# A change to a kernel

A Trainium2 kernel in Tile. Each change is traced through the code before it is run; then its result is given, and at the end why.

## The inputs

The reference program's inputs, by name, type and shape:

~~~text
x: float32 [4, 512, 512]
ctx_2048: float32 [4, 64, 512]
itok_Sx4_0_63: int32 [512, 4]
g_xattn: float32 [2]
g_ffn: float32 [2]
L0_xattn_desc_router: float32 [64, 512]
L0_xattn_W_q: float32 [512, 512]
L0_xattn_b_q: float32 [512]
L0_ffn_gate_w: float32 [32, 512]
L0_ffn_bias: float32 [32]
L0_ffn_w_gate: float32 [32, 256, 512]
L0_ffn_w_up: float32 [32, 256, 512]
L0_ffn_w_down: float32 [32, 512, 256]
L0_ffn_sg: float32 [256, 512]
L0_ffn_su: float32 [256, 512]
L0_ffn_sd: float32 [512, 256]
L1_ffn_router_w: float32 [8, 512]
L1_ffn_gate_w: float32 [8, 512, 352]
L1_ffn_up_w: float32 [8, 512, 352]
L1_ffn_down_w: float32 [8, 352, 512]
L1_ffn_s_gate_w: float32 [512, 704]
L1_ffn_s_gate_b: float32 [704]
L1_ffn_s_up_w: float32 [512, 704]
L1_ffn_s_up_b: float32 [704]
L1_ffn_s_down_w: float32 [704, 512]
L1_ffn_s_down_b: float32 [512]
~~~

## The kernel

This version passes the check below. Parts that the changes do not touch are left out, as marked.

~~~python
import math
from contextlib import ExitStack
import concourse.bass as bass
import concourse.tile as tile
from concourse import mybir
from concourse._compat import with_exitstack
from concourse.masks import make_identity
F32 = mybir.dt.float32
I32 = mybir.dt.int32
BF16 = mybir.dt.bfloat16
AF = mybir.ActivationFunctionType
ALU = mybir.AluOpType
AX = mybir.AxisListType
PSUM = bass.MemoryType.PSUM
DRAM = bass.MemoryType.DRAM
P = 128
B, S, D = 4, 512, 512
T = B * S
NT = T // P
TB = S // P
DC = D // P
N = 64
KSET = 4
HEADS = 16
HD = D // HEADS
E0, K0, I0, CAP = 32, 6, 256, 192
SCALE0 = 1.5
LIMIT0 = 10.0
HC = CAP - P
NT2 = 3 * E0 // 2
YS = 2 * CAP + 1
NS = E0 // 2 * YS
E1, I1 = 8, 352
NT4 = (2 * T + E1 * (P - 1)) // P
NTS = 2 * T // P + E1 // 2
ALL = 9
FETCH = [K0] * ALL + [5, 4, 3, 3, 3, 2, 2]
NROW = 9
ORDER = """
s*4 e3 s e3 s*2 e3 s e3 s*3 e2 s e3 k e2 e3 s*4 e3 s n0 e2 n0 s*2 e2 s n0 e3 t0 n0 t0 n0 s e2 s t0 s e2 t0 s*3 k s q
s e2 s*5 d0 a0 d0 e2 s a0 s a1 a0 s*5 d0 s*2 d0 s d0*2 a1 s*2 l0 n1 a0 n1*3 d0 t1*3 a0 d0 n1 t1 l0 a1 s l0 l1 a1 d1
a1 s a0 s a1 s n3*2 d1 l1 d1 s n3 s*2 d1 l1 t3 n3 s*2 d0 d1 d0 n3 s*2 t3 s*2 t3 s*2 r0 t3 d1 r0 s*3 n2*2 d1 n2 d3 t2
d1 d3 t2 d1 n2*2 t2*2 l3 l2 d2 r0 l3 l2 d1 d2 l3 d2 l2 d2 r1 p d2 r1 p d2 p r1 p d3*2 p*3 r1 d2 r0 d2 p d3 d2 p d2
d3 p d3 w d3*2 w d3 p
"""
FIRST_ORDER = """
j*4 z*2 c0*2 j*2 z c0 j b0 j c0 z c1*3 b0 c1 x0 z x1 j f0*2 j f1 f0 m0 f1*2 m0 m1 m0 m1 j m1 c2 n0 h0 c2*2 j c2
j h0 c2 b1 c2 h0 c2*2 t0*3 i0 t0 j n1 i1*2 x2 b1 i1 h1 t1*2 f2 t1*2 f2*2 g0*2 m2*5 r0 n2 r0 e1 r0 e1 r0 h2*3 e1
h2*5 t2*5 r0 t2*3 g1 e1 g1 r1 e1 r1*2 e0 r1 e0*2 e1*2 o e0 o*3 e0 o e1 o*2 e0 o e0 r1 e0
"""
NYK = 7
NAHEAD = 19
SUMS = """
3 7 0 4 8 3 7 0 4 8 3 7 0 4 8 3 7 0 4 12 8 0 12 4 8 8 0 4 12 7 15 11 1 7 3 11 3 11 15 1 13 13 13 9 9 5 1 9 9 1 5
5 9 5 5 1 5 1 6 2 10 6 6 6 2 6 14 2 2 2 14 10 10 2 10 6
"""
NW = 3
NW0 = 4
WROW = 2 * DC * I1
FROM = 43
IS = [2 * P + P // 2, 3 * P]
GROUPS = [[TB * b + g for b in range(B)] for g in range(TB)]
EARLY = 2
PLACE = {t: (g, j) for g, ts in enumerate(GROUPS) for j, t in enumerate(ts)}
EPS = 1e-5
BIG = 3.0e38
SENT = -3.3e38
HIT = 3.3e38
EXP = [1.000000032258689, 0.4999999419164143, 0.16666430800008777, 0.041668004726484326,
       0.008374195651311374, 0.0013843606757282282]
ATANH = [2.0000000079251326, 0.6666631453227477, 0.4002491838338203, 0.2796046659571802,
         0.28179035143824765]
@with_exitstack
def flamingo_gated(
    ctx: ExitStack,
    tc: tile.TileContext,
    x, xT, ctxs, kblk, vblk, itok, g_xattn, g_ffn,
    descT, w_q, b_q,
    gate0T, bias0, wgu0, wd0, wsgu0, wsd0,
    gate1T, wgu1, wd1, wsgu1a, wsgu1b, wsd1, sgb1, sub1, sdb1,
    out,
):
    nc = tc.nc
    V, A, G, PE = nc.vector, nc.scalar, nc.gpsimd, nc.tensor
    const = ctx.enter_context(tc.tile_pool(name="const", bufs=1))
    dram = ctx.enter_context(tc.tile_pool(name="dram", bufs=1, space=DRAM))
    sm = ctx.enter_context(tc.tile_pool(name="sm", bufs=2))
    work = ctx.enter_context(tc.tile_pool(name="work", bufs=2))
    ps_t = ctx.enter_context(tc.tile_pool(name="ps_t", bufs=2, space=PSUM))
    ps = ctx.enter_context(tc.tile_pool(name="ps", bufs=2, space=PSUM))
    h_dram = dram.tile([T, D + E0], F32, name="h_dram")
    y_dram = dram.tile([NS + P, D], F32, name="y_dram")
    cnt_dram = dram.tile([(NT + 1) * E0, P], F32, name="cnt_dram")
    h4_dram = dram.tile([T, D], F32, name="h4_dram")
    y4_dram = dram.tile([2 * T, D], F32, name="y4_dram")
    xs = [const.tile([P, D], F32, name=f"x{t}") for t in range(NT)]
    lnT = [const.tile([P, DC, S], F32, name=f"lnT{g}") for g in range(B)]
    descT_sb = const.tile([P, DC, N], F32, name="descT_sb")
    nc.sync.dma_start(out=descT_sb, in_=descT)
    wq_sb = []
    for ec in range(DC):
        wq = work.tile([P, D], F32, name=f"wq{ec}", tag="row", bufs=NROW)
        nc.sync.dma_start(out=wq, in_=w_q[ec * P : (ec + 1) * P, :])
        wq_sb.append(wq)
    bq_sb = const.tile([P, DC], F32, name="bq_sb")
    nc.sync.dma_start(out=bq_sb, in_=b_q)
    itok_sb = const.tile([P, TB, KSET], I32, name="itok_sb")
    nc.sync.dma_start(out=itok_sb, in_=itok.rearrange("(s p) k -> p s k", p=P))
    for h in range(2):
        nc.scalar.dma_start(out=lnT[h], in_=xT[h])
    gx = const.tile([P, 2], F32, name="gx")
    nc.scalar.dma_start(out=gx, in_=g_xattn.partition_broadcast(P))
    gf = const.tile([P, 2], F32, name="gf")
    nc.scalar.dma_start(out=gf, in_=g_ffn.partition_broadcast(P))
    ctx_sb = const.tile([P, B // 2, D], F32, name="ctx_sb")
    gate0_sb = const.tile([P, DC, E0], F32, name="gate0_sb")
    bias0_sb = const.tile([P, E0], F32, name="bias0_sb")
    gate1_sb = const.tile([P, DC, E1], F32, name="gate1_sb")
    for g in range(B):
        if g == 2:
            for h in range(2):
                nc.sync.dma_start(out=lnT[g + h], in_=xT[g + h])
        for t in GROUPS[g]:
            nc.sync.dma_start(out=xs[t], in_=x[t * P : (t + 1) * P, :])
        if g == 0:
            nc.sync.dma_start(out=ctx_sb, in_=ctxs.rearrange("(k r) n d -> (r n) k d", r=2))
        if g == 1:
            nc.sync.dma_start(out=gate0_sb, in_=gate0T)
            nc.sync.dma_start(out=bias0_sb, in_=bias0.partition_broadcast(P))
    nc.sync.dma_start(out=gate1_sb, in_=gate1T)
    A.activation(gx, gx, AF.Tanh)
    A.activation(gf, gf, AF.Tanh)
    ident = const.tile([P, P], F32, name="ident")
    make_identity(nc, ident)
    ones = const.tile([P, P], F32, name="ones")
    V.memset(ones, 1.0)
    tri = const.tile([P, P], F32, name="tri")
    G.affine_select(
        out=tri, in_=ones, compare_op=ALU.is_gt, fill=0.0, base=0,
        pattern=[[1, P]], channel_multiplier=-1,
    )
    inv_n = const.tile([P, P], F32, name="inv_n")
    V.memset(inv_n, 1.0 / N)
    tokid = const.tile([P, NT], I32, name="tokid")
    G.iota(tokid, pattern=[[P, NT]], base=0, channel_multiplier=1)
    tok1 = const.tile([P, NT], F32, name="tok1")
    G.tensor_scalar(tok1, tokid, 1.0, None, ALU.add)
    scope12 = ExitStack()
    sm12 = scope12.enter_context(tc.tile_pool(name="sm12", bufs=1))
    tri1 = sm12.tile([P, P], F32, name="tri1")
    G.tensor_tensor(tri1, tri, ident, ALU.add)
    ident2 = sm12.tile([P, N], F32, name="ident2")
    G.tensor_tensor(ident2, ident[:, :N], ident[:, N:], ALU.add)
    iota_i = sm12.tile([P, N], I32, name="iota_i")
    G.iota(iota_i, pattern=[[1, N]], base=0, channel_multiplier=0)
    iota_f = sm12.tile([P, N], F32, name="iota_f")
    G.tensor_copy(iota_f, iota_i)
    NQ = NT2 // 3
    slot_no = const.tile([P, NQ, 3], F32, name="slot_no")
# ... lines 160 to 164 left out
    odd = const.tile([P, NQ, 3], F32, name="odd")
# ... lines 166 to 168 left out
    expert_i = sm12.tile([P, NQ, 3], I32, name="expert_i")
    G.iota(expert_i, pattern=[[2, NQ], [0, 3]], base=0, channel_multiplier=0)
    expert = const.tile([P, NQ, 3], F32, name="expert")
    G.tensor_copy(expert, expert_i)
    G.tensor_tensor(expert, expert, odd, ALU.add)
    neg4e = const.tile([P, NQ, 3], F32, name="neg4e")
    G.tensor_scalar(neg4e, expert, -float(P // E0), None, ALU.mult)
    zrow_i = sm12.tile([P, NQ, 2], I32, name="zrow_i")
    G.iota(zrow_i, pattern=[[-YS, NQ], [-2 * CAP, 2]], base=NS, channel_multiplier=1)
    zrow = sm12.tile([P, NQ, 2], F32, name="zrow")
    G.tensor_copy(zrow, zrow_i)
    way = sm12.tile([P, NQ, 2], F32, name="way")
    G.memset(way, -1.0)
    G.memset(way[:, :, 1], 1.0)
    wall = const.tile([P, NW, WROW + 3 * D], F32, name="wall")
# ... lines 184 to 187 left out
    def rsqrt_near(y, w, a):
        q = w[1]
        V.tensor_scalar(y.bitcast(I32), a.bitcast(I32), -0.5, 1597463007.0, ALU.mult, ALU.add)
        V.tensor_tensor(w[0], y, y, ALU.mult)
        V.tensor_tensor(w[0], w[0], a, ALU.mult)
        V.tensor_scalar(q, w[0], 0.375, -1.25, ALU.mult, ALU.add)
        V.tensor_tensor(q, q, w[0], ALU.mult)
        V.scalar_tensor_tensor(y, q, 1.875, y, ALU.add, ALU.mult)
    def rsqrt(a, n, tag):
        y = sm.tile([P, n], F32, name=f"rs_{tag}", tag=f"rs_{n}")
        w = sm.tile([P, 2, n], F32, name=f"rw_{tag}", tag=f"rw_{n}")
        rsqrt_near(y, (w[:, 0], w[:, 1]), a)
        w = w[:, 0]
        V.tensor_tensor(w, y, y, ALU.mult)
        V.scalar_tensor_tensor(w, w, -0.5, a, ALU.mult, ALU.mult)
        V.scalar_tensor_tensor(y, w, 1.5, y, ALU.add, ALU.mult)
        return y
    def rsqrt_beside(a, n, tag, scale=1.0):
        y = sm.tile([P, n], F32, name=f"rs_{tag}", tag=f"rs_{n}")
        w = sm.tile([P, 2, n], F32, name=f"rw_{tag}", tag=f"rw_{n}")
# ... lines 208 to 220 left out
    def exp_parts(e, c, m, q):
        magic = 12582912.0
        V.tensor_scalar(c, c, -87.0, None, ALU.max)
        V.tensor_scalar(m, c, 1.4426950408889634, magic, ALU.mult, ALU.add)
        V.tensor_scalar(m, m, magic, None, ALU.subtract)
        V.scalar_tensor_tensor(c, m, -0.693359375, c, ALU.mult, ALU.add)
        V.scalar_tensor_tensor(c, m, 2.12194440e-4, c, ALU.mult, ALU.add)
        V.tensor_scalar(q, c, EXP[-1], None, ALU.mult)
        for a in EXP[-2::-1]:
            V.scalar_tensor_tensor(q, q, a, c, ALU.add, ALU.mult)
        V.tensor_scalar(c.bitcast(I32), m, 127.0, 8388608.0, ALU.add, ALU.mult)
        V.scalar_tensor_tensor(e, q, 1.0, c, ALU.add, ALU.mult)
    def exp_neg(e, a, n, tag):
        m = sm.tile([P, n], F32, name=f"em_{tag}", tag=f"em_{tag}")
        q = sm.tile([P, n], F32, name=f"eq_{tag}", tag=f"eq_{tag}")
        exp_parts(e, a, m, q)
    def transposed(dst, src, name, part=slice(0, P)):
        pt = ps_t.tile([P, DC, P], F32, name=name, tag="pt")
        for c in range(DC):
            PE.transpose(pt[:, c, :], src[:, c * P : (c + 1) * P], ident)
        A.copy(dst, pt[:, :, part])
    def top_picks(s, k, width, v8, rep, mr):
        n = s.shape[1]
        for j in range(n):
            V.max(out=v8[:, j, :], in_=s[:, j, :width])
        V.tensor_copy(rep[:, :, :k], v8[:, :, :k])
        for j in range(n):
            V.match_replace(
                out=mr[:, j, :], in_to_replace=rep[:, j, :], in_values=s[:, j, :], imm_value=HIT
            )
    before = ExitStack()
    ENG = mybir.EngineType
    before.enter_context(tc.manual_schedule(engines={ENG.PE, ENG.DVE, ENG.Activation, ENG.Pool}))
    inv_sqrt_d = 1.0 / math.sqrt(D)
    NP = 2 * TB
    def tiles2(p):
        return [GROUPS[2 * p + a][k] for k in range(B) for a in range(2)]
    zero = work.tile([P, D], F32, name="zero", tag="row", bufs=NROW)
    G.memset(zero, 0.0)
    full = sm12.tile([E0, P], F32, name="full")
# ... lines 261 to 264 left out
    chain = sm12.tile([P, 7, NP * E0], F32, name="chain")
    flat = chain.rearrange("p a n -> p (a n)")
    itok_f = sm12.tile([P, TB, KSET], F32, name="itok_f")
    G.tensor_copy(itok_f, itok_sb)
    mask, bm = chain[:, 0, :].rearrange("p (g n) -> p g n", n=N), sm12.tile([P, TB, N], F32, name="bm")
# ... lines 270 to 277 left out
    mT = sm12.tile([P, DC, N], F32, name="mT")
    lim = const.tile([P, 2], F32, name="lim")
    def means1():
        pm = ps.tile([P, D], F32, name="pm", tag="g")
# ... lines 282 to 287 left out
        pb = ps.tile([1, N], F32, name="pb", tag="u")
# ... lines 289 to 293 left out
        msum = sm12.tile([P, 1], F32, name="msum")
        mrow = work.tile([P, D], F32, name="mrow", tag="sg")
# ... lines 296 to 298 left out
        bq_desc = sm12.tile([1, N], F32, name="bq_desc")
        V.tensor_copy(bq_desc, pb)
        yield
        pmt = ps.tile([P, DC + 1, N], F32, name="pmt", tag="u")
# ... lines 303 to 319 left out
    s1 = sm12.tile([P, NP, N + 6], F32, name="s1")
    G.memset(s1[:, :, N:], SENT)
    v1, rep1 = [sm12.tile([P, NP, 8], F32, name=n) for n in ("v1", "rep1")]
    G.memset(rep1, SENT)
    PARTS = [[0], [1], [2, 3]]
    stats1, scores1, wa1, gates1, roots1 = {}, {}, {}, {}, {}
    def tiles1(u):
        return [t for g in PARTS[u] for t in GROUPS[g]]
    def look1(u):
        n = len(tiles1(u))
        s6 = sm12.tile([P, n, 6], F32, name=f"s61_{u}", tag=f"s61_{u}")
        mv = stats1[u] = sm12.tile([P, n, 2], F32, name=f"mv1_{u}", tag=f"mv1_{u}")
        for j, t in enumerate(tiles1(u)):
            V.bn_stats(s6[:, j, :], xs[t])
            V.bn_aggr(mv[:, j, :], s6[:, j, :])
            yield
    def root1(u):
        n = len(tiles1(u))
        va = sm12.tile([P, n], F32, name=f"va1_{u}", tag=f"va1_{u}")
        G.tensor_scalar(va, stats1[u][:, :, 1], EPS, None, ALU.add)
        roots1[u] = rsqrt_beside(va, n, f"a{u}", inv_sqrt_d)
        yield
    def score1(p):
        pss = ps.tile([P, S], F32, name=f"pss{p}", tag="g")
# ... lines 344 to 350 left out
        sT = work.tile([P, S], F32, name=f"sT{p}", tag="sg")
        A.copy(sT, pss)
        scores1[p] = ps_t.tile([P, B, 2 * N], F32, name=f"pst{p}", tag="pt")
# ... lines 354 to 356 left out
    def pick1(u):
        na = len(PARTS[u])
        n = B * na
        a = sm12.tile([P, 2, n], F32, name=f"a1_{u}", tag="a1", bufs=2)
# ... lines 361 to 364 left out
        sv = s.rearrange("p (a k) n -> p a k n", a=na)[:, :, :, :N]
        p, a0 = divmod(PARTS[u][0], 2)
        V.tensor_tensor(
            sv, scores1[p].rearrange("p k (a n) -> p a k n", n=N)[:, a0 : a0 + na],
            rs.rearrange("p (a k) -> p a k", a=na)[:, :, :, None].to_broadcast([P, na, B, N]), ALU.mult,
        )
# ... lines 371 to 382 left out
        wa = wa1[u] = sm12.tile([P, n, N], F32, name=f"wa{u}", tag=f"wa{n}")
# ... lines 384 to 388 left out
    norms2 = [sm12.tile([P, 5, NP], F32, name=f"n2_{p}") for p in range(2)]
    def mix1(u):
# ... lines 391 to 393 left out
        pw = ps_t.tile([P, na, 2, P], F32, name=f"pw{u}", tag="pt")
# ... lines 395 to 398 left out
        wT = work.tile([P, 2, 2, P], F32, name=f"wT{u}", tag="xnT", bufs=3)
        A.copy(wT[:, :na], pw)
        yield
        def sums(kk, a):
            for r in range(2):
                k = 2 * kk + r
                j, i = B * a + k, 2 * k + off + a
                t = tiles1(u)[j]
                po = ps.tile([P, D], F32, name=f"po1_{t}", tag="ou"[(kk * na + a) % 2])
                h = slice(r * N, (r + 1) * N)
                PE.matmul(po, lhsT=wT[h, a, kk, :], rhs=ctx_sb[h, kk, :], start=True, stop=True)
                V.scalar_tensor_tensor(
                    xs[t], po, gates1[u][:, j : j + 1], xs[t], ALU.mult, ALU.add, accum_out=a5[:, 4, i : i + 1]
                )
        def means(c):
            V.tensor_scalar(a5[:, 0, c], a5[:, 4, c], -1.0 / D, None, ALU.mult)
        def squares(i):
            t = tiles2(p)[i]
            sq = work.tile([P, S], F32, name=f"sq{t}", tag="sg")
            A.activation(sq, xs[t], AF.Square, bias=a5[:, 0, i : i + 1], accum_out=a5[:, 1, i : i + 1])
# ... lines 419 to 427 left out
    def cols(t):
        g, j = PLACE[t]
        return lnT[g][:, :, j * P : (j + 1) * P]
    def columns(u):
        off = PARTS[u][0] % 2
        return slice(0, NP) if len(PARTS[u]) == 2 else slice(off, NP, 2)
    scale2 = {}
    def norm2(u):
        n = len(tiles1(u))
        a5 = norms2[PARTS[u][0] // 2]
        nm, ss, va, nb, _ = [a5[:, j, columns(u)] for j in range(5)]
        G.tensor_scalar(va, ss, 1.0 / D, EPS, ALU.mult, ALU.add)
        rs = rsqrt_beside(va, n, f"b{u}")
        G.tensor_tensor(nb, nm, rs, ALU.mult)
        scale2[u] = rs, nb
        yield
    def order2(u):
        return tiles2(1) if len(PARTS[u]) == 2 else tiles1(u)
    hs = {}
    ways = {}
    def rows2_(u):
        rs, nb = scale2[u]
        for j, t in enumerate(order2(u)):
            h = hs[t] = work.tile([P, D], F32, name=f"h{t}", tag="row", bufs=NROW)
            if ways[u] == "A":
                A.activation(h, xs[t], AF.Identity, bias=nb[:, j : j + 1], scale=rs[:, j : j + 1])
            else:
                V.tensor_scalar(h, xs[t], rs[:, j : j + 1], nb[:, j : j + 1], ALU.mult, ALU.add)
            nc.sync.dma_start(out=h_dram[t * P : (t + 1) * P, :D], in_=h)
            yield
    def turn2(u):
        for t in order2(u):
            transposed(cols(t), hs.pop(t), f"pth{t}")
            yield
    class Way:
        def __init__(self, steps, where, key, value):
            self.steps, self.where, self.key, self.value = steps, where, key, value
        def __next__(self):
            self.where[self.key] = self.value
            return next(self.steps)
    lgs = {}
    def logits2(p):
        pl = ps.tile([P, S], F32, name=f"pl{p}", tag="u")
# ... lines 471 to 477 left out
        lT = work.tile([P, S], F32, name=f"lT{p}", tag="sg")
        A.copy(lT[: 2 * E0, :], pl[: 2 * E0, :])
        plt = ps_t.tile([P, B, 2 * E0], F32, name=f"plt{p}", tag="pt")
        for k in range(B):
            PE.transpose(plt[:, k, :], lT[: 2 * E0, k * P : (k + 1) * P], ident[: 2 * E0, : 2 * E0])
        lgs[p] = sm12.tile([P, NP * E0], F32, name=f"lg{p}", tag="lg", bufs=2)
        A.copy(lgs[p], plt.rearrange("p k e -> p (k e)"))
        yield
    s2 = sm12.tile([P, NP, E0 + 2], F32, name="s2")
    G.memset(s2[:, :, E0:], SENT)
    v2, rep2 = [sm12.tile([P, NP, 8], F32, name=n) for n in ("v2", "rep2")]
    G.memset(rep2, SENT)
    sel2 = sm12.tile([P, B, TB, E0], F32, name="sel2")
    rows2 = sm12.tile([P, B, TB, E0], F32, name="rows2")
    G.memset(rows2[:, :, 0, :], 0.0)
    def gate2(p):
# ... lines 494 to 529 left out
        r = sm12.tile([P, NP], F32, name=f"r2_{p}", tag="r2")
# ... lines 531 to 533 left out
        wts = sm12.tile([P, B, 2, E0], F32, name=f"wts{p}", tag="wts")
# ... lines 535 to 541 left out
    def load_w0(w, wgu_d, wd_d):
        wgu = wbuf0[w % NW0][:, : 2 * DC * I0].rearrange("p (c i) -> p c i", c=DC)
        wd = wbuf0[w % NW0][:, 2 * DC * I0 :].rearrange("p (c d) -> p c d", d=D)
        nc.sync.dma_start(out=wgu, in_=wgu_d)
        nc.sync.dma_start(out=wd, in_=wd_d)
        return wgu, wd
    adds = {}
    def shared0(g, wgu, wd):
        it = work.tile([P, I0 // P, S], F32, name=f"it0s_{g}", tag="it")
        for ic in range(I0 // P):
            pg = ps.tile([P, S], F32, name=f"pg0s_{g}_{ic}", tag="g")
            pu = ps.tile([P, S], F32, name=f"pu0s_{g}_{ic}", tag="u")
# ... lines 554 to 560 left out
            sg = work.tile([P, 512], F32, name=f"sg0s_{g}_{ic}", tag="sg")
# ... lines 562 to 565 left out
        for j, t in enumerate(GROUPS[g]):
            po = ps.tile([P, D], F32, name=f"po0s_{t}", tag="o")
# ... lines 568 to 580 left out
    def run(steps):
        for _ in steps:
            pass
    def filler():
        while True:
            pj = ps_t.tile([P, DC, P], F32, name="pj", tag="pt")
            for c in range(DC):
                PE.matmul(pj[:, c, :], lhsT=ones, rhs=ones, start=True, stop=True)
            yield
    def in_steps(order, does):
        does = does | {"j": filler()}
        for what in order.split():
            what, _, n = what.partition("*")
            for _ in range(int(n or 1)):
                next(does[what])
        for what, steps in does.items():
            assert what == "j" or next(steps, steps) is steps, what
    upto = sm12.tile([P, B + 1, E0], F32, name="upto")
    G.memset(upto[:, 0, :], 0.0)
    row_sum = sm12.tile([P, B, E0], F32, name="row_sum")
    look2 = const.tile([P, NT2], I32, name="look2")
    tok2 = const.tile([P, NT2], F32, name="tok2")
    slots2 = slot_no.rearrange("p q r -> p (q r)")
    get2 = const.tile([P, NT2], I32, name="get2")
    rows_of = const.tile([P, NT, 8], I32, name="rows_of")
# ... lines 606 to 609 left out
    def count2():
# ... lines 611 to 615 left out
        pcnt = ps.tile([P, B, P], F32, name="pcnt", tag="u")
# ... lines 617 to 619 left out
        ptot = ps.tile([P, NT, E0], F32, name="ptot", tag="g")
# ... lines 621 to 623 left out
        counts = work.tile([P, B, P], F32, name="counts", tag="row", bufs=NROW)
# ... lines 625 to 633 left out
        ppos = ps.tile([P, NT, E0], F32, name="ppos", tag="o")
# ... lines 635 to 638 left out
        in_tile = sm12.tile([P, 2, E0], F32, name="in_tile")
# ... lines 640 to 648 left out
        lookf = sm12.tile([P, NQ, 3], F32, name="lookf")
# ... lines 650 to 686 left out
    def views4(w):
        wgu = wbuf[w % NW][:, :WROW].rearrange("p (a c i) -> p a c i", a=2, c=DC)
        return wgu, wbuf[w % NW][:, WROW:].rearrange("p (c d) -> p c d", d=D)
    chunks = [(0, P), (P, P), (2 * P, I1 - 2 * P)]
    def views_s4(u, w):
        gu, d = wbuf[w % NW][:, : 2 * DC * IS[u]], wbuf[w % NW][:, 2 * DC * IS[u] :]
        return gu.rearrange("p (a c i) -> p a c i", a=2, c=DC), d[:, : (3 - u) * D].rearrange("p (c d) -> p c d", d=D)
    def load_shared4(u, w, queue=nc.sync):
        wgu, wd = views_s4(u, w)
        queue.dma_start(out=wgu, in_=(wsgu1a, wsgu1b)[u])
        queue.dma_start(out=wd[:, 0:2, :], in_=wsd1[u * IS[0] :, :][: 2 * P, :].rearrange("(c p) d -> p c d", p=P))
        if u == 0:
            for h in range(2):
                queue.dma_start(out=wd[h * N : (h + 1) * N, 2, :], in_=wsd1[2 * P : IS[0], :])
# ... lines 701 to 703 left out
    def parts0(i):
        q, r = divmod(i, 3)
        if r == 1:
            return [(slice(0, HC), 2 * q), (slice(HC, P), 2 * q + 1)]
        return [(slice(0, P), 2 * q + r // 2)]
    def weights0(e):
        weights[e] = load_w0(1 + e, wgu0[e], wd0[e])
    FIND = [range(i, i + 1) for i in range(4)] + [range(i, i + 4) for i in range(4, NT2, 4)]
    found = {}
    def find0(k):
        if k < 4:
            found[k] = work.tile([P, 1, P], F32, name=f"found{k}", tag="row", bufs=NROW)
        else:
            found[k] = work.tile([P, 4, P], F32, name=f"found{k}", tag="xn")
# ... lines 718 to 727 left out
    def count0(k):
        c, n, f = slice(FIND[k][0], FIND[k][-1] + 1), len(FIND[k]), found.pop(k)
        V.tensor_tensor(f[:, :n], f[:, :n], slots2[:, c, None].to_broadcast([P, n, P]), ALU.is_le)
        tok = tok2[:, c]
        ct = sm.tile([P, 4], F32, name=f"ct{k}", tag="ct")
        V.tensor_reduce(ct[:, :n], f[:, :n], AX.X, ALU.add)
        V.tensor_tensor(tok, tok, ct[:, :n], ALU.add)
        V.tensor_scalar(get2[:, c], tok, float(T - 1), None, ALU.min)
    def get0(i):
        rows0[i] = work.tile([P, D + E0], F32, name=f"xb{i}", tag="row", bufs=NROW)
        G.indirect_dma_start(
            out=rows0[i],
            out_offset=None,
            in_=h_dram[:, :],
            in_offset=bass.IndirectOffsetOnAxis(ap=get2[:, i : i + 1], axis=0),
            bounds_check=T - 1,
            oob_is_err=False,
        )
    xbTs = [lnT[q][:, :, : 3 * P] for q in range(2)]
    H0 = P + HC
    def in0(i):
        q, r = divmod(i, 3)
        xb = rows0.pop(i)
        transposed(xbTs[q % 2][:, :, r * P : (r + 1) * P], xb, f"ptb{i}")
        share[i] = sm.tile([P, 1], F32, name=f"share{i}", tag="share", bufs=8)
        for p_, e in parts0(i):
            V.tensor_copy(share[i][p_, :], xb[p_, D + e : D + e + 1])
    def up0(e):
        q, s_ = divmod(e, 2)
        x_ = xbTs[q % 2][:, :, s_ * H0 : (s_ + 1) * H0]
        two = [ps.tile([P, 2, H0], F32, name=f"{n}{e}", tag=n) for n in "gu"]
# ... lines 759 to 765 left out
        sg = work.tile([P, 2, H0], F32, name=f"sgb{e}", tag="sg")
        A.activation(sg, two[0], AF.Silu)
        its[e] = work.tile([P, 2, H0], F32, name=f"itb{e}", tag="it")
        V.tensor_tensor(its[e], two[1], sg, ALU.mult)
    def down0(i):
        po = ps.tile([P, D], F32, name=f"pob{i}", tag="o")
# ... lines 772 to 779 left out
        y = work.tile([P, D], F32, name=f"y{i}", tag="row", bufs=NROW)
        V.tensor_scalar(y, po, share.pop(i), None, ALU.mult)
        return y
    def mean3(b):
        pmn = ps.tile([P, D], F32, name=f"pmn{b}", tag="o")
        h = slice(b % 2 * N, (b % 2 + 1) * N)
        PE.matmul(pmn, lhsT=inv_n[h, :], rhs=ctx_sb[h, b // 2, :], start=True, stop=True)
        for t in range(b * TB, (b + 1) * TB):
            n = N if t % TB == TB - 1 else P
            V.scalar_tensor_tensor(xs[t][:n, :], pmn[:n, :], gx[:n, 1:2], xs[t][:n, :], ALU.mult, ALU.add)
# ... lines 790 to 802 left out
    k2 = sm12.tile([P, NT, 8], F32, name="k2")
# ... lines 804 to 806 left out
    some = [t for t in range(NT) if FETCH[t] < K0]
    over = sm12.tile([P, len(some)], F32, name="over")
    for j, t in enumerate(some):
        V.tensor_scalar(over[:, j : j + 1], k2[:, t, FETCH[t] : FETCH[t] + 1], 0.0, None, ALU.is_gt)
    beyond = const.tile([P, 1], I32, name="beyond")
# ... lines 812 to 823 left out
    def late(i, n):
        if i >= FROM:
            for _ in range(min(n, len(todo) - NASK + NAHEAD)):
                if len(coming) == NYK - 1:
                    add4()
                ask4(i)
    def after0(i):
# ... lines 831 to 852 left out
        if i == 17:
            pov = ps.tile([P, len(some)], F32, name="pov", tag="o")
            PE.matmul(pov, lhsT=ones, rhs=over, start=True, stop=True)
            n_over = sm12.tile([P, 1], F32, name="n_over")
# ... lines 857 to 882 left out
    c4 = ctx.enter_context(tc.tile_pool(name="c4", bufs=1))
    sm4 = ctx.enter_context(tc.tile_pool(name="sm4", bufs=2))
    scope3 = ExitStack()
    between = scope3.enter_context(tc.tile_pool(name="between", bufs=1))
    TURN = [0, 1, 3, 2]
    T2 = 2 * TB
    s4, mr4 = [[c4.tile([P, T2, E1 + 6], F32, name=f"{n}_{i}") for i in range(2)] for n in ("s4", "mr4")]
    v84, rep4 = [[c4.tile([P, T2, 8], F32, name=f"{n}_{i}") for i in range(2)] for n in ("v84", "rep4")]
    sel4 = [c4.tile([P, T2, E1], F32, name=f"sel4_{i}") for i in range(2)]
# ... lines 892 to 894 left out
    prior4 = c4.tile([P, NT + 1, E1], F32, name="prior4")
    G.memset(prior4[:, 0, :], 0.0)
    base_i = c4.tile([P, E1], I32, name="base_i")
    G.iota(base_i, pattern=[[-T, E1]], base=E1 * T, channel_multiplier=0)
    base4 = c4.tile([P, E1], F32, name="base4")
    G.tensor_copy(base4, base_i)
    block4 = c4.tile([P, NT, 2], F32, name="block4")
    block_i = c4.tile([P, NT, 2], I32, name="block_i")
# ... lines 903 to 910 left out
    share4 = c4.tile([P, NT, 2], F32, name="share4")
    past = c4.tile([P, NT4, E1 - 1], F32, name="past")
    neg_i = past.rearrange("p i e -> p (i e)")[:, :P].bitcast(I32)
    G.iota(neg_i, pattern=[[-1, P]], base=-1, channel_multiplier=0)
    neg_p = c4.tile([P, P], F32, name="neg_p")
    G.tensor_copy(neg_p, neg_i)
    cmask = c4.tile([P, N], F32, name="cmask")
# ... lines 918 to 922 left out
    gate1p = c4.tile([P, DC, 32], F32, name="gate1p")
    G.memset(gate1p, 0.0)
    G.tensor_copy(gate1p[:, :, :E1], gate1_sb)
    fold = c4.tile([P, E1], F32, name="fold")
# ... lines 927 to 929 left out
    tile_i = c4.tile([P, NT4], I32, name="tile_i")
# ... lines 931 to 935 left out
    tile_f, tile_r, same = [c4.tile([P, NT4], F32, name=n) for n in ("tile_f", "tile_r", "same")]
# ... lines 937 to 939 left out
    part_f = c4.tile([P, 1], F32, name="part_f")
    G.tensor_copy(part_f, tokid[:, 0:1])
    stats4 = [c4.tile([P, 3, TB], F32, name=f"st4_{g}") for g in range(B)]
    def look4(t):
        g, j = PLACE[t]
        V.tensor_scalar(stats4[g][:, 1, j : j + 1], stats4[g][:, 0, j : j + 1], -1.0 / D, None, ALU.mult)
        sq = work.tile([P, D], F32, name=f"sq4_{t}", tag="xn")
        A.activation(
            sq, xs[t], AF.Square, bias=stats4[g][:, 1, j : j + 1], accum_out=stats4[g][:, 2, j : j + 1]
        )
    def fetch(t, k, pool, tag, bufs, rows=NS + P):
        yk = pool.tile([P, D], F32, name=f"yk{t}_{k}", tag=tag, bufs=bufs)
        G.indirect_dma_start(
            out=yk,
            out_offset=None,
            in_=y_dram[:rows, :],
            in_offset=bass.IndirectOffsetOnAxis(ap=rows_of[:, t, k : k + 1], axis=0),
            bounds_check=rows - 1,
            oob_is_err=False,
        )
        return yk
    def open_after(i):
        q, r = divmod(i, 3)
        return 2 * (NQ - 1 - q) + (2, 1, 0)[r]
# ... lines 964 to 968 left out
    NASK = len(todo)
    def ask4(i):
        if todo and (i == NT2 - 1 or len(todo) > NASK - NAHEAD):
            t, k = todo.pop(0)
            rows = NS + P
            assert i == NT2 - 1 or t < ALL and ready[k] <= i
            if t < ALL:
                q, r = divmod(ready[k], 3)
                rows = q * YS + (P, 2 * P + 1, YS)[r]
            coming.append((t, k, fetch(t, k, between, "yk", NYK, rows)))
    def add4():
        t, k, yk = coming.pop(0)
        g, j = PLACE[t]
        if k < FETCH[t] - 1:
            V.tensor_tensor(xs[t], xs[t], yk, ALU.add)
        else:
            V.scalar_tensor_tensor(
                xs[t], xs[t], 1.0, yk, ALU.mult, ALU.add, accum_out=stats4[g][:, 0, j : j + 1]
            )
            look4(t)
    def sums4():
        while coming:
            add4()
            ask4(NT2 - 1)
            yield
    def scales4(g, tag):
        a = sm4.tile([P, 2, TB], F32, name=f"va4_{tag}", tag="va4", bufs=3)
        V.tensor_scalar(a[:, 0, :], stats4[g][:, 2, :], 1.0 / D, EPS, ALU.mult, ALU.add)
        rs = rsqrt(a[:, 0, :], TB, f"ln4_{tag}")
        V.tensor_tensor(a[:, 1, :], stats4[g][:, 1, :], rs, ALU.mult)
        return rs, a[:, 1, :]
    rows4n = {}
    def norm4(g):
        rs, nb = scales4(g, f"d{g}")
        for j, t in enumerate(GROUPS[g]):
            yield
            rows4n[t] = work.tile([P, D], F32, name=f"xn4_{t}", tag="row", bufs=NROW)
            A.activation(rows4n[t], xs[t], AF.Identity, bias=nb[:, j : j + 1], scale=rs[:, j : j + 1])
            nc.sync.dma_start(out=h4_dram[t * P : (t + 1) * P, :], in_=rows4n[t])
        yield
    def turn_in4(g):
        for t in GROUPS[g]:
            transposed(cols(t), rows4n.pop(t), f"pt4_{t}")
            yield
    def logits4(g):
        pl = ps.tile([P, S], F32, name=f"pl4_{g}", tag="u")
        for c in range(DC):
            PE.matmul(pl[32 * c : 32 * c + 32, :], lhsT=gate1p[:, c, :], rhs=lnT[g][:, c, :], start=True, stop=True)
        lT = work.tile([P, S], F32, name=f"lT4_{g}", tag="xn")
        A.copy(lT, pl)
        yield
        pl = ps_t.tile([P, TB, E1], F32, name=f"plt4_{g}", tag="pt")
# ... lines 1021 to 1037 left out
    def places4(i):
        pos = ps.tile([P, T2, E1], F32, name=f"pos4_{i}", tag="u")
        PE.matmul(pos, lhsT=tri, rhs=sel4[i], start=True, stop=False)
        PE.matmul(pos, lhsT=ones, rhs=prior4[:, i * T2 : (i + 1) * T2, :], start=False, stop=True)
        return pos
    keys4, k84, column4, hots = {}, {}, {}, {}
    def route4(i):
# ... lines 1045 to 1055 left out
        col = column4[i] = c4.tile([P, T2, 2], F32, name=f"col4_{i}")
        row = c4.tile([P, T2, 2], F32, name=f"row4_{i}")
# ... lines 1058 to 1061 left out
        yield
        assert not todo
        row = row.rearrange("p t k -> p (t k)")
        hots[i] = []
        for j in range(2):
            hot = between.tile([P, 8, P], BF16, name=f"hot{i}_{j}", tag="yk", bufs=NYK)
            V.tensor_tensor(
                hot, neg_p[:, None, :].to_broadcast([P, 8, P]),
                row[:, 8 * j : 8 * j + 8, None].to_broadcast([P, 8, P]), ALU.is_equal,
            )
            hots[i].append(hot)
            yield
    def shares4(i):
        s, v8, sel, key, k8 = s4[i], v84[i], sel4[i], keys4[i], k84[i]
        p = sm4.tile([P, T2, E1], F32, name=f"p4_{i}", tag="p4", bufs=1)
        a = sm4.tile([P, T2, E1], F32, name=f"a4_{i}", tag="a4", bufs=1)
        V.tensor_tensor(a, s[:, :, :E1], v8[:, :, 0:1].to_broadcast([P, T2, E1]), ALU.subtract)
        exp_neg(p.rearrange("p t e -> p (t e)"), a.rearrange("p t e -> p (t e)"), T2 * E1, "d")
        yield
        V.tensor_tensor(p, p, sel, ALU.mult)
        r = sm4.tile([P, T2], F32, name=f"r4_{i}", tag="r4")
        V.tensor_reduce(r, p, AX.X, ALU.add)
        V.reciprocal(r, r)
        V.tensor_scalar(r, r, gf[:, 1:2], None, ALU.mult)
        V.tensor_tensor(p, p, r[:, :, None].to_broadcast([P, T2, E1]), ALU.mult)
        yield
        for k in range(2):
            V.tensor_tensor(a, key, k8[:, :, k : k + 1].to_broadcast([P, T2, E1]), ALU.is_equal)
            V.tensor_tensor(a, a, p, ALU.mult)
            V.tensor_reduce(share4[:, i * T2 : (i + 1) * T2, k], a, AX.X, ALU.add)
        yield
    gb_sb = c4.tile([P, 2, 3], F32, name="gb_sb")
    ub_sb = c4.tile([P, 2, 3], F32, name="ub_sb")
    nc.sync.dma_start(out=gb_sb, in_=sgb1)
    nc.sync.dma_start(out=ub_sb, in_=sub1)
    def keys3(b, queue=nc.sync):
        if b < 2:
            kb = between.tile([P, DC, 4, N], F32, name=f"kb{b}", tag="kb", bufs=2)
            vb = between.tile([P, HEADS // 2, 2, HD], F32, name=f"vb{b}", tag="vb", bufs=2)
        else:
            w = wbuf0[0][:, b % 2 * W0 // 2 :][:, : W0 // 2]
            kb = w[:, : DC * 4 * N].rearrange("p (c h n) -> p c h n", h=4, n=N)
            vb = w[:, DC * 4 * N :].rearrange("p (g h d) -> p g h d", h=2, d=HD)
        queue.dma_start(out=kb, in_=kblk[b])
        queue.dma_start(out=vb, in_=vblk[b])
        return kb, vb
    spare = [lnT[3], wbuf0[2][:, : DC * S].rearrange("p (c s) -> p c s", s=S)]
    pairs3 = [(2 * pair, 2 * pair + 1) for pair in range(2)]
    kv3 = {b: keys3(b) for b in pairs3[0]}
    for q in range(FROM // 3, NQ):
        pair0(q)
    after0(NT2 - 1)
    loop.close()
    by_hand.close()
    with tc.If(nc.values_load(beyond[0:1, :], min_val=0, max_val=P * NT) > 0):
        for t in some:
            for k in range(FETCH[t], K0):
                V.tensor_tensor(xs[t], xs[t], fetch(t, k, work, "row", NROW), ALU.add)
    by_hand.enter_context(tc.manual_schedule(engines={ENG.PE, ENG.DVE}))
    last = c4.tile([P, 1], F32, name="last")
    V.tensor_copy(last, xs[NT - 1][:, 0:1])
    cneg = c4.tile([P, N], F32, name="cneg")
    V.tensor_scalar(cneg, cmask, 1.0, 10000.0, ALU.subtract, ALU.mult)
    inv_sqrt_hd = 1.0 / math.sqrt(HD)
    queries = []
    def query3():
        rs, nb = scales4(B - 1, "q")
        for j, t in enumerate(GROUPS[B - 1]):
            q = work.tile([P, D], F32, name=f"q{t}", tag="row", bufs=NROW)
            A.activation(q, xs[t], AF.Identity, bias=nb[:, j : j + 1], scale=rs[:, j : j + 1])
            queries.append(q)
    def stage3(pair):
        bs = pairs3[pair]
        last = GROUPS[B - 1][2 * pair : 2 * pair + 2]
        qs = queries[2 * pair : 2 * pair + 2]
        qT2 = work.tile([P, 2, DC, N], F32, name=f"qT{pair}", tag="xnT", bufs=3)
        qTs = [qT2[:, j] for j in range(2)]
        for qT, q, t in zip(qTs, qs, last):
            transposed(qT, q, f"ptq{t}", part=slice(P - N, P))
        yield
        at_, aT_ = [spare[pair][:, c : c + 2, :] for c in (0, 2)]
        at = at_.rearrange("p c (h k) -> p (c h) k", k=N)
        aT = aT_.rearrange("p c (r m) -> p (c r) m", m=P)
        pqs = []
        kbs, vbs = zip(*[kv3[b] for b in bs])
        for half in range(2):
            pq = ps.tile([P, 8, N], F32, name=f"pq{pair}_{half}", tag="gu"[half])
            for j, b in enumerate(bs):
                for cc in range(2):
                    c = 2 * half + cc
                    PE.matmul(
                        pq[j * N : (j + 1) * N, 4 * cc : 4 * cc + 4, :],
                        lhsT=qTs[j][:, c, :], rhs=kbs[j][:, c, :, :], start=True, stop=True,
                    )
            pqs.append(pq)
        yield
        for half, pq in enumerate(pqs):
            V.scalar_tensor_tensor(
                at[:, 8 * half : 8 * half + 8, :], pq, inv_sqrt_hd,
                cmask[:, None, :].to_broadcast([P, 8, N]), ALU.mult, ALU.mult,
            )
        V.tensor_tensor(at, at, cneg[:, None, :].to_broadcast([P, HEADS, N]), ALU.add)
        mx = sm.tile([P, HEADS], F32, name=f"mx{pair}", tag="mx")
        V.tensor_reduce(mx, at, AX.X, ALU.max)
        V.tensor_tensor(at, at, mx[:, :, None].to_broadcast([P, HEADS, N]), ALU.subtract)
        A.activation(at, at, AF.Exp)
        yield
        V.tensor_reduce(mx, at, AX.X, ALU.add)
        V.reciprocal(mx, mx)
        V.tensor_tensor(at, at, mx[:, :, None].to_broadcast([P, HEADS, N]), ALU.mult)
        yield
        for half in range(2):
            pt = ps_t.tile([P, 4, P], F32, name=f"pta{pair}_{half}", tag="pt")
            for r in range(4):
                h0 = 8 * half + 2 * r
                PE.transpose(pt[:, r, :], at[:, h0 : h0 + 2, :].rearrange("p h k -> p (h k)"), ident)
            A.copy(aT[:, 4 * half : 4 * half + 4, :], pt)
        pas = []
        for j, b in enumerate(bs):
            pa = ps.tile([P, D], F32, name=f"pa{b}", tag="o")
            for r in range(HEADS // 2):
                PE.matmul(
                    pa[N:P, r * 2 * HD : (r + 1) * 2 * HD],
                    lhsT=aT[:, r, j * N : (j + 1) * N], rhs=vbs[j][:, r, :, :], start=True, stop=True,
                )
            pas.append(pa)
        yield
        for t, pa in zip(last, pas):
            g, j = PLACE[t]
            V.scalar_tensor_tensor(
                xs[t][N:, :], pa[N:, :], gx[N:, 1:2], xs[t][N:, :], ALU.mult, ALU.add,
                accum_out=stats4[g][N:, 0, j : j + 1],
            )
            look4(t)
        yield
    def shared4(u, w, g, wd2=None):
        wgu, wd = views_s4(u, w)
        it = work.tile([P, 3, S], F32, name=f"it1_{u}_{g}", tag="it")
        for ic in range(3):
            pg = ps.tile([P, S], F32, name=f"pg1_{u}_{g}_{ic}", tag="g")
            pu = ps.tile([P, S], F32, name=f"pu1_{u}_{g}_{ic}", tag="u")
            parts = [(slice(0, P), slice(0, S))]
            if u == 0 and ic == 2:
                parts = [(slice(h * N, (h + 1) * N), slice(h * S // 2, (h + 1) * S // 2)) for h in range(2)]
            n = S // len(parts)
            i = slice(ic * P, min(ic * P + P, IS[u]))
            for a, p_ in enumerate((pg, pu)):
                for c in range(DC):
                    for m, k in parts:
                        PE.matmul(
                            p_[m, :n], lhsT=wgu[:, a, c, i], rhs=lnT[g][:, c, k], start=(c == 0), stop=(c == DC - 1)
                        )
            yield
            sg = work.tile([P, S], F32, name=f"sg1_{u}_{g}_{ic}", tag="sg")
            A.activation(sg[:, :n], pg[:, :n], AF.Silu, bias=gb_sb[:, u, ic : ic + 1])
            V.scalar_tensor_tensor(
                it[:, ic, :n], pu[:, :n], ub_sb[:, u, ic : ic + 1], sg[:, :n], ALU.add, ALU.mult
            )
            yield
        for j in range(TB // 2):
            two = (j, j + TB // 2)
            pos = [ps.tile([P, D], F32, name=f"po1_{u}_{g}_{k}", tag="o") for k in two]
            for po, k in zip(pos, two):
                last = 2 if u == 0 else 3
                for ic in range(last):
                    PE.matmul(
                        po, lhsT=it[:, ic, k * P : (k + 1) * P], rhs=wd[:, ic, :] if ic < 2 else wd2,
                        start=(ic == 0), stop=(ic == 2),
                    )
            if u == 0:
                for h, po in enumerate(pos):
                    h = slice(h * N, (h + 1) * N)
                    PE.matmul(po, lhsT=it[h, 2, j * P : (j + 1) * P], rhs=wd[h, 2, :], start=False, stop=True)
            for po, k in zip(pos, two):
                t = GROUPS[g][k]
                V.scalar_tensor_tensor(xs[t], po, gf[:, 1:2], xs[t], ALU.mult, ALU.add)
                if u == 1:
                    nc.sync.dma_start(out=out[t * P : (t + 1) * P, :], in_=xs[t])
                yield
    def gather(out_, src, idx, n):
        G.indirect_dma_start(
            out=out_,
            out_offset=None,
            in_=src[:, :],
            in_offset=bass.IndirectOffsetOnAxis(ap=idx, axis=0),
            bounds_check=n - 1,
            oob_is_err=False,
        )
    at4 = [W4 + 1 + i if i < NTS else W5 + 1 + (i - NTS) % 2 for i in range(NT4)]
    wrow, gat4, put4 = [c4.tile([P, NT4], I32, name=n) for n in ("wrow", "gat4", "put4")]
    used = c4.tile([P, 1], I32, name="used")
    def weights_up4(i):
        gather(views4(at4[i])[0].rearrange("p a c i -> p (a c i)"), wgu1, wrow[:, i : i + 1], E1 * P)
    def weights_down4(i):
        gather(views4(at4[i])[1].rearrange("p c d -> p (c d)"), wd1, wrow[:, i : i + 1], E1 * P)
    def weights4(i):
        weights_up4(i)
        weights_down4(i)
    def plan4():
        total4 = ps.tile([P, E1], F32, name="total4", tag="o")
        PE.matmul(total4, lhsT=ones, rhs=prior4[:, NT, :], start=True, stop=True)
        yield
        magic = 12582912.0
        ntl = c4.tile([P, E1], F32, name="ntl")
        first = [c4.tile([P, 4 + E1], F32, name=f"first{n}") for n in range(2)]
        a, b = [v[:, 4:] for v in first]
        for v in first:
            V.memset(v[:, :5], 0.0)
        V.tensor_scalar(ntl, total4, 1.0 / P, 0.5 - 1.0 / (2 * P), ALU.mult, ALU.add)
        V.tensor_scalar(ntl, ntl, magic, magic, ALU.add, ALU.subtract)
        V.tensor_tensor(a[:, 1:], ntl[:, : E1 - 1], first[0][:, 4:5].to_broadcast([P, E1 - 1]), ALU.add)
# ... lines 1273 to 1277 left out
        eid, column = [c4.tile([P, NT4], F32, name=n) for n in ("eid", "column")]
# ... lines 1279 to 1287 left out
        less = c4.tile([P, E1], F32, name="less")
# ... lines 1289 to 1294 left out
        for j in range(4):
            i, n = j // 2, slice(j % 2 * TB, (j % 2 + 1) * TB)
            if j < 2:
                at = between.tile([P, 2, 2 * TB, NT4], BF16, name=f"at4_{j}", tag="yk", bufs=NYK)
            else:
                at = work.tile([P, 2, 2 * TB, NT4], BF16, name=f"at4_{j}", tag="row", bufs=NROW)
# ... lines 1301 to 1314 left out
        pslot = ps.tile([P, 2, NT4], F32, name="pslot", tag="u")
# ... lines 1316 to 1321 left out
        slot = tile_r
# ... lines 1323 to 1335 left out
    def logs(g):
        lg = logits4(g)
        next(lg)
        yield
        take = next(lg)
        yield
        take()
        yield
    def loads():
        load_shared4(0, W4, A)
        yield
        kv3.update({b: keys3(b, A) for b in pairs3[1]})
        yield
    def first_weights():
        for i in range(NW - 1):
            weights4(i)
            yield
    def query():
        query3()
        yield
# ... lines 1356 to 1363 left out
    d4 = ctx.enter_context(tc.tile_pool(name="d4", bufs=1))
    wd2 = d4.tile([P, D], F32, name="wd2")
    nc.sync.dma_start(out=wd2, in_=wsd1[IS[0] + 2 * P :, :])
    db = d4.tile([P, D], F32, name="db")
# ... lines 1368 to 1370 left out
    def rows4(i):
        xrs[i] = work.tile([P, D], F32, name=f"xr{i}", tag="row", bufs=NROW)
        gather(xrs[i], h4_dram, gat4[:, i : i + 1], T)
    def in4(i):
        xrTs[i] = work.tile([P, DC, P], F32, name=f"xrT{i}", tag="xnT", bufs=3)
        x32 = work.tile([P, DC, B4, 32], F32, name=f"x32_{i}", tag="row", bufs=NROW)
        A.copy(x32, xrs.pop(i).rearrange("p (r c d) -> p c r d", r=B4, c=DC))
        transposed(xrTs[i], x32.rearrange("p c r d -> p (c r d)"), f"ptr{i}")
    def pair_rows4(i):
        rp = d4.tile([P, 2, D], F32, name=f"rp{i}", tag="rp", bufs=3)
        for j in range(2):
            gather(rp[:, j, :], h4_dram, gat4[:, i + j : i + j + 1], T)
        q = d4.tile([P, 2, B4, P], F32, name=f"q{i}", tag="q", bufs=2)
        for a in range(B4):
            for r in range(DC):
                nc.sync.dma_start(
                    out=q[32 * r : 32 * r + 32, :, a, :], in_=rp[32 * a : 32 * a + 32, :, r * P : (r + 1) * P]
                )
        for j in range(2):
            xqs[i + j] = q[:, j]
    def in4_blocks(i):
        xrTs[i] = work.tile([P, DC, P], F32, name=f"xrT{i}", tag="xnT", bufs=3)
        V.transpose(
            out=xrTs[i].rearrange("p c (a t) -> p a c t", a=B4),
            in_=xqs.pop(i).rearrange("p a (c t) -> p a c t", t=32),
        )
    def up4(i):
        (wgu, _), xbT = views4(at4[i]), xrTs.pop(i)
        pg = ps.tile([P, I1], F32, name=f"pgr{i}", tag="g")
        pu = ps.tile([P, I1], F32, name=f"pur{i}", tag="u")
        for a, p_ in enumerate((pg, pu)):
            for c in range(DC):
                PE.matmul(p_, lhsT=xbT[:, c, :], rhs=wgu[:, a, c, :], start=(c == 0), stop=(c == DC - 1))
        sg = work.tile([P, 512], F32, name=f"sgr{i}", tag="sg")
        A.activation(sg[:, :I1], pg, AF.Silu)
        V.tensor_tensor(sg[:, :I1], pu, sg[:, :I1], ALU.mult)
        sgs[i] = sg
    def turn4(i, tag="it"):
        pt = ps_t.tile([P, 3, P], F32, name=f"pti{i}", tag="pt")
        it = work.tile([P, 3, P], F32, name=f"itr{i}", tag=tag)
        sg = sgs.pop(i)
        for ic, (i0, ni) in enumerate(chunks):
            PE.transpose(pt[:ni, ic, :], sg[:, i0 : i0 + ni], ident)
        A.copy(it[:, 0:2, :], pt[:, 0:2, :])
        A.copy(it[: I1 - 2 * P, 2, :], pt[: I1 - 2 * P, 2, :])
        its[i] = it
    def down4(i):
        (_, wd), it = views4(at4[i]), its.pop(i)
        po = ps.tile([P, D], F32, name=f"por{i}", tag="o")
        for ic, (i0, ni) in enumerate(chunks):
            PE.matmul(po, lhsT=it[:ni, ic, :], rhs=wd[:ni, ic, :], start=(ic == 0), stop=(ic == 2))
        yr = work.tile([P, D], F32, name=f"yr{i}", tag="row", bufs=NROW)
# ... lines 1423 to 1433 left out
    after = [shared4(1, W5, g, wd2) for g in range(B)]
    shares = [shares4(i) for i in range(2)]
    BYPE = 4
# ... lines 1437 to 1481 left out
    for t in [t for ts in GROUPS for t in ts]:
        g, j = PLACE[t]
        n = TURN.index(g) * TB + j
        for k in range(2):
            yr = work.tile([P, D], F32, name=f"y4_{t}_{k}", tag="row", bufs=NROW)
# ... lines 1487 to 1492 left out
    def k_major(w):
        w = np.asarray(w)
        *lead, k, m = w.shape
        w = w.reshape(*lead, k // P, P, m)
        return np.ascontiguousarray(np.moveaxis(w, -3, -2))
    def by_32(w):
        w = np.asarray(w)
        *lead, k, m = w.shape
        w = w.reshape(*lead, P // 32, k // P, 32, m)
        return np.ascontiguousarray(np.moveaxis(w, -3, -2).reshape(*lead, P, k // P, m))
    def t(w):
        return np.swapaxes(np.asarray(w), -1, -2)
    def beside(g, u):
        return np.concatenate([t(g), t(u)], axis=-1)
    def by_chunk(v):
        v = np.asarray(v)
        v = np.concatenate([v[: IS[0]], v[IS[0] - P // 2 :]])
        return np.ascontiguousarray(v.reshape(2, 3, P).transpose(2, 0, 1))
    def shared1(part):
        return np.stack([k_major(np.asarray(i[f"L1_ffn_s_{n}_w"])[:, part]) for n in ("gate", "up")], axis=1)
# ... lines 1513 to 1554 left out
def kernel(**inputs):
# ... lines 1556 to 1559 left out
    for name, a in _host_layout(inputs).items():
        arrays[f"in_{name}_dram"] = a
        args.append(
            nc.dram_tensor(f"in_{name}_dram", a.shape, mybir.dt.from_np(a.dtype), kind="ExternalInput").ap()
        )
    args.append(nc.dram_tensor("out_0_dram", (T, D), F32, kind="ExternalOutput").ap())
# ... lines 1566 to 1570 left out
~~~

## The check

Each version is built for the chip and then run in the instruction-level simulator with its race detector on. The run must end, and the outputs must be finite and agree with the reference within bounds. A version can fail by a data race, a semaphore race, a deadlock, NaN or inf, wrong values, a read of memory that it has not written, or a refusal by the build. The simulator fills memory that was never written with NaN and refuses most reads of bytes that still belong to an earlier tile. Tile gives a tile its slot at its first write; tiles of one tag take their slots in the order in which the code first writes them, while other ready work may be reordered; a deadlock over slots is found when the kernel is built.

## Change 1, to the kernel above

~~~diff
--- before.py
+++ after.py
@@ -38,10 +38,10 @@
 NROW = 9
 ORDER = """
 s*4 e3 s e3 s*2 e3 s e3 s*3 e2 s e3 k e2 e3 s*4 e3 s n0 e2 n0 s*2 e2 s n0 e3 t0 n0 t0 n0 s e2 s t0 s e2 t0 s*3 k s q
-s e2 s*5 d0 a0 d0 e2 s a0 s a1 a0 s*5 d0 s*2 d0 s d0*2 a1 s*2 l0 n1 a0 n1*3 d0 t1*3 a0 d0 n1 t1 l0 a1 s l0 l1 a1 d1
-a1 s a0 s a1 s n3*2 d1 l1 d1 s n3 s*2 d1 l1 t3 n3 s*2 d0 d1 d0 n3 s*2 t3 s*2 t3 s*2 r0 t3 d1 r0 s*3 n2*2 d1 n2 d3 t2
-d1 d3 t2 d1 n2*2 t2*2 l3 l2 d2 r0 l3 l2 d1 d2 l3 d2 l2 d2 r1 p d2 r1 p d2 p r1 p d3*2 p*3 r1 d2 r0 d2 p d3 d2 p d2
-d3 p d3 w d3*2 w d3 p
+s e2 s*5 d0 a0 d0 e2 s a0 s a1 a0 d0 d0 a0 s*2 a0 d0 s*3 d0 a1 s*2 a0 s*3 l0 n1 n1*3 d0 t1*3 d0 n1 t1 l0 a1*2 s l0
+l1 a1 d1 a1 s a0 s a1 s n3*2 d1 l1 d1 s n3 s*2 d1 l1 t3 n3 s*2 d0 d1 d0 n3 s*2 t3 s*2 t3 s*2 r0 t3 d1 r0 s*3 n2*2 d1
+n2 d3 t2 d1 d3 t2 d1 n2*2 t2*2 l3 l2 d2 r0 l3 l2 d1 d2 l3 d2 l2 d2 r1 p d2 r1 p d2 p r1 p d3*2 p*3 r1 d2 r0 d2 p d3
+d2 p d2 d3 p d3 w d3*2 w d3 p
 """
 FIRST_ORDER = """
 j*4 z*2 c0*2 j*2 z c0 j b0 j c0 z c1*3 b0 c1 x0 z x1 j f0*2 j f1 f0 m0 f1*2 m0 m1 m0 m1 j m1 c2 n0 h0 c2*2 j c2
@@ -1164,6 +1164,7 @@
         mx = sm.tile([P, HEADS], F32, name=f"mx{pair}", tag="mx")
         V.tensor_reduce(mx, at, AX.X, ALU.max)
         V.tensor_tensor(at, at, mx[:, :, None].to_broadcast([P, HEADS, N]), ALU.subtract)
+        yield
         A.activation(at, at, AF.Exp)
         yield
         V.tensor_reduce(mx, at, AX.X, ALU.add)
~~~

### Trace

1. Hunks, in order.
 - `ORDER`: a rewritten tail moves `a0`, `a1`, `d0` and `s` steps. It concerns the PSUM tags `g`, `u`, `o`, `pt`.
 - `stage3`: one more `yield` between the DVE subtract on `at` and `A.activation(at, at, AF.Exp)`. No shape, tag or operand changes.

2. Do the step counts still fit? The exhaustion test in `in_steps` is `next(steps, steps) is steps`. `stage3` had 6 yields and now has 7. The old text has six `a0` and six `a1`. The new text has `a0` at: after `d0`, after `e2 s`, after `a1`, after `d0 d0`, after `s*2`, after `s*2` again, and in `s a0 s a1`, which makes 7. `a1`: 1, 1, `a1*2`, then `a1 d1 a1`, then the last, also 7. The counts agree. The key table is in left-out lines. Only `stage3` changed its yield count, and only `a0`/`a1` changed theirs, so those keys bind to it.

3. Other keys over the rewritten part. `s`: old 1+5+1+1+5+2+1+2+1 = 19, new 1+5+1+1+2+3+2+3+1 = 19. `d0`: old 1+1+1+1+2+1+1 = 8, new 1+1+2+1+1+1+1 = 8, plus two later in `d0 d1 d0`, giving 10. `shared4` yields 3*2 + 2*2 = 10, which fits. `n1` 5, `t1` 4, `l0` 3 and `e2` 2 are all unchanged. No assertion fires.

4. Does `n1` now meet unfinished sums of group 1? The `s` steps before the first `n1` on these lines are 18 in both texts (old 1+5+1+1+5+2+1+2, new 1+5+1+1+2+3+2+3). `n3*2` still follows the seventh `a0` and the seventh `a1`, so the `stats4` of group 3 are complete. Closed.

5. The exp split. After `yield`, ACT still reads the `at` that DVE wrote and the reduce still follows it in the code. Tile tracks the dependency on that tile. `mx` has two buffers for two pairs. Closed.

6. Tags `g` and `u`. `a0` step 2 allocates pq0 (g) and pq1 (u), read by DVE in `a0` step 3. The next users are `d0` steps 3 and 5, each read by DVE one `d0` step later. `a1` step 2 comes after `d0` step 6 and holds one g and one u until `a1` step 3. Between them only `l0` takes a `u` in its first step, copied out by ACT. At most two per tag are held. No cycle here.

7. Tag `o`: `ps` has `bufs=2` and none of these calls overrides it. The users in `stage3` and `shared4` are `pas.append(pa)`, two tiles per `stage3`, and `pos = [ps.tile(..., tag="o") for k in two]`, two per `j`. New step numbers of `stage3`: 1 transposes, 2 pq, 3 scores, 4 exp, 5 normalise, 6 writes both `pa`, 7 reads both `pa` with `V.scalar_tensor_tensor(xs[t][N:, :], pa[N:, :], ...)`.
 The new text, numbered: `d0.1 a0.1 d0.2 e2 s a0.2 s a1.1 a0.3 d0.3 d0.4 a0.4 s*2 a0.5 d0.5 s*3 d0.6 a1.2 s*2 a0.6 s*3 l0.1 n1.1 n1*3 d0.7 t1*3 d0.8 ... a1.6 s a0.7`.

8. Question: who holds `o` at `d0.7`? `a0.6` has filled both slots with pa0 and pa1, and their only reader is `a0.7`, near the end. `d0.7` runs PE matmuls into two fresh `o` tiles, then `V.scalar_tensor_tensor(xs[t], po, ...)`. The PE write needs a `pa` released. The release needs the DVE instruction of `a0.7`. `by_hand.enter_context(tc.manual_schedule(engines={ENG.PE, ENG.DVE}))` keeps DVE in written order, so `a0.7` stands behind the `d0.7` read of `po`, and that read waits for the blocked PE matmul. This is a cycle: PE `d0.7`, slot of pa, DVE `a0.7`, DVE `d0.7`, PE `d0.7`.

9. Test against the old order, where the same cycle should be absent. There the `pa` writes were `a0.5`, placed after `d0.7` (`n1*3 d0 t1*3 a0 d0`). The `o` tiles then were: po, po (read at `d0.7` and `d0.8`), then pa0, pa1. The second `pa` write waits only for the DVE read in `d0.8`, which needs matmuls already issued. The next `o` users were the `a1.5` writes, which PE could hold back until DVE reached `a0.6`. The only DVE work between those was `s`, which reads gathered rows. No cycle there, so the difference is real: `a0.6` moved ahead of `d0.7` while its reader stayed late.

10. Could another path free `pa`? ACT does not read it, and PE `d0.7` cannot pass. The second `o` pair of `d0` (step 9) comes later still. `pt` tiles are drained by `A.copy` in the same step and add nothing.

11. Weighing: counts, sums, `g`/`u` and the exp split hold. The slot cycle on `o` is certain under the in-order PE and DVE queues and is met while the kernel is built. The unseen key table is the only reservation, and the counts 7 and 10 pin it. A deadlock is forecast.

Verdict before the run: it deadlocks (chance of passing: 4 in 100).

### Result

The version deadlocked.

~~~text
DeadlockException: Deadlock detected!
Tile po1_0_0_0_4011 (needed by I-4013, InstMatmult from kernel.py::1228) is waiting for a slot of tag 'o' of pool 'ps' (bufs=2); all of that tag's slots are held by pa0_3942, pa1_3951.
Tile yk6_4_4132 (needed by I-4135, InstDMACopy from kernel.py::952) is waiting for a slot of tag 'yk' of pool 'between' (bufs=7); all of that tag's slots are held by yk10_0_3926, yk2_0_3921, yk2_1_4061, yk6_0_3903, yk6_1_3961, yk6_2_3969, yk6_3_3977.
If the tiles on a line above must be live at the same time, raise bufs= for their tag or give some of them another tag.
  line 1567, in kernel: with tile.TileContext(nc) as tc:
~~~

## Trying a fix

Step 8 found this fault. In the message, `po1_0_0_0` is the `d0.7` tile, and `pa0` and `pa1` are the `a0.6` tiles holding both slots of tag `o`. The `yk` line likely follows from stalled DVE adds. The repair puts `a0.6` after `d0.7`.

~~~diff
--- before.py
+++ after.py
@@ -39,5 +39,5 @@
 ORDER = """
 s*4 e3 s e3 s*2 e3 s e3 s*3 e2 s e3 k e2 e3 s*4 e3 s n0 e2 n0 s*2 e2 s n0 e3 t0 n0 t0 n0 s e2 s t0 s e2 t0 s*3 k s q
-s e2 s*5 d0 a0 d0 e2 s a0 s a1 a0 d0 d0 a0 s*2 a0 d0 s*3 d0 a1 s*2 a0 s*3 l0 n1 n1*3 d0 t1*3 d0 n1 t1 l0 a1*2 s l0
+s e2 s*5 d0 a0 d0 e2 s a0 s a1 a0 d0 d0 a0 s*2 a0 d0 s*3 d0 a1 s*2 s*3 l0 n1 n1*3 d0 t1*3 a0 d0 n1 t1 l0 a1*2 s l0
 l1 a1 d1 a1 s a0 s a1 s n3*2 d1 l1 d1 s n3 s*2 d1 l1 t3 n3 s*2 d0 d1 d0 n3 s*2 t3 s*2 t3 s*2 r0 t3 d1 r0 s*3 n2*2 d1
 n2 d3 t2 d1 d3 t2 d1 n2*2 t2*2 l3 l2 d2 r0 l3 l2 d1 d2 l3 d2 l2 d2 r1 p d2 r1 p d2 p r1 p d3*2 p*3 r1 d2 r0 d2 p d3
~~~

The first `pa` write now waits only for the DVE read in `d0.7`, the second for the one in `d0.8`; both have their matmuls issued before. `a1.6` then waits for `a0.7`, with only `s` between, as in the passing order. All counts stay, seven for `a0`, and the early exp and the new yield remain. The remaining risk is a second cycle among left-out steps such as the `yk` gathers, which looks small. Chance of passing: 92 in 100.

The patched version passed the check.

The pass confirms that `a0.6` behind `d0.7` cures the deadlock; the patched version was not run on a chip. It gives up only the earlier place of `a0.6`. Bringing `a0.7` forward ahead of `d0.7` is another candidate, untested. "The early exp" is false: exp moved from the third to the fourth `a0`, behind two `d0`. "Left-out steps such as the `yk` gathers" is false too: `sums4`, `ask4` and `fetch` are printed.

## Why change 1 failed

A slot is freed only after the last access to its tile, here a DVE read, and `manual_schedule(engines={ENG.PE, ENG.DVE})` keeps both queues in written order. A step that needs a slot of a full tag must therefore not put its own DVE read ahead of the read that frees one. Before the change, the write of the `pa` pair stood behind the seventh `d0`. The only other writes to `o` between that write and its last read were those of the fifth `a1`, and their own DVE reads came after the reads of the first pair.

On a chip. The build stops while the instructions are being ordered, so no program exists and nothing reaches a chip.

The trace in hindsight. The forecast was right, and step 8 decided it. The recounts hold: seven `a0`, seven `a1`, ten `d0`, 19 `s` on the rewritten stretch with 18 before the first `n1`, and 3*2 + 2*2 = 10 yields in `shared4`. Step 9 rightly found the old order free of the cycle.

Step 10 says "`pt` tiles are drained by `A.copy` in the same step". That holds for the printed `pt` tiles of `stage3` and `transposed`, but the drain of `plt4` in `logits4` is left out, so for that tile it was a guess; nothing hangs on it. Step 6 says the `g` and `u` tiles of `d0` steps 3 and 5 are "each read by DVE"; only `pu` is, while `pg` is read by ACT in `A.activation(sg[:, :n], pg[:, :n], AF.Silu, ...)`. Both reads are still one `d0` step later, so its slot count stands.

The key table behind steps 2 and 3 is unseen. The tile names in the message support the mapping for `a0` and `d0`, and the pass of the patched version fits it. The `yk` line was not foreseen; it went away with the `o` line, with no `yk` line changed, which fits a consequence of the stopped DVE.

To carry over. When generator steps are reordered or split under a manual schedule, number the steps and, for each pool tag, list who holds the slots from the writing step to the reading step. Any other user of a full tag placed between them, with its own read on the same in-order engine ahead of the releasing read, closes a cycle.
